# A change to a kernel

A Trainium2 kernel in raw Bass. Each change is traced through the code before it is run; then its result is given, and at the end why.

## The kernel

This version passes the check below. Parts that the changes do not touch are left out, as marked.

~~~python
import concourse.bass as bass
from concourse import mybir
from contextlib import ExitStack
fp32 = mybir.dt.float32
i32 = mybir.dt.int32
bf16 = mybir.dt.bfloat16
ALU = mybir.AluOpType
ACT = mybir.ActivationFunctionType
AX = mybir.AxisListType
P = 128
N = 3125
F = 256
E = 103125
TILES = -(-N // P)
NP = TILES * P
GROUP = 5
GROUPS = TILES // GROUP
# ... lines 18 to 22 left out
    def sb(self, name, shape, dt=fp32):
        return self.ctx.enter_context(self.nc.sbuf_tensor(f"{self.name}_{name}", shape, dt))
    def ps(self, name, shape, dt=fp32):
        return self.ctx.enter_context(self.nc.psum_tensor(f"{self.name}_{name}", shape, dt))
    def sem(self, name):
        self.sems.append(self.nc.alloc_semaphore(f"{self.name}_{name}"))
        return self.sems[-1]
# ... lines 30 to 32 left out
def rows(dram, g, n):
    return dram[bass.ds(g * n, n), :].rearrange("(t p) d -> p t d", p=P)
def across(vector, n):
    return vector.rearrange("(a n) -> a n", a=1).to_broadcast([P, n])
# ... lines 37 to 68 stand in the diff
        xn_ready = s.sem("xn_ready")
        turned = s.sem("turned")
# ... lines 71 to 126 stand in the diff
                    add_more(pool)
# ... lines 128 to 215 stand in the diff
    deep = w2 is not None
    KC = 2 if deep else MB
    halves = [(0, 3), (3, GROUP)]
    routed = len(router) == 4
    with ExitStack() as ctx:
        s = Scope(nc, ctx, name)
        ident = s.sb("ident", [P, P])
# ... lines 223 to 244 left out
        stats = s.sb("stats", [P, GROUP, 6])
        mv = s.sb("mv", [P, GROUP, 2])
        std = s.sb("std", [P, GROUP])
        rstd = s.sb("rstd", [P, GROUP])
        xn = s.sb("xn", [P, GROUP, F])
        xT = s.sb("xT", [P, 2, GROUP * P])
# ... lines 251 to 255 left out
        before = s.sb("before", [P, Ex, Ex])
# ... lines 257 to 272 left out
        const_loaded = s.sem("const_loaded")
# ... lines 274 to 279 left out
        var_ready = s.sem("var_ready")
        std_ready = s.sem("std_ready")
        xn_ready = s.sem("xn_ready")
        turned = s.sem("turned")
        xT_ready = s.sem("xT_ready")
# ... lines 285 to 298 left out
        stored = s.sem("stored")
# ... lines 300 to 325 left out
        for to, of in by_feature:
# ... lines 327 to 583 left out
PAIR = 2 * P
REGION = NP + PAIR
def sparse_moe_phase(nc, name, ident_dram, before_dram, x_dram, out_dram, sorted_dram, result_dram, router, gate, w1, act_1, b1,
                     w2, b2, w3, b3, inner_norm=None):
    Ex, _, H = w1.shape
    MB = H // P
# ... lines 590 to 592 left out
    BLOCKS = TILES + Ex
# ... lines 594 to 598 left out
        ident = s.sb("ident", [P, P])
# ... lines 600 to 621 left out
        xn = s.sb("xn", [P, TILES, F])
        second = s.sb("second", [P, TILES, F])
        stats = s.sb("stats", [P, GROUP, 6])
        mv = s.sb("mv", [P, GROUP, 2])
        std = s.sb("std", [P, GROUP])
        rstd = s.sb("rstd", [P, GROUP])
# ... lines 628 to 643 left out
        place = s.sb("place", [P, 2, TILES])
# ... lines 645 to 664 left out
        xs = s.sb("xs", [P, 2, F])
        xT = s.sb("xT", [P, 2, PAIR])
# ... lines 667 to 674 left out
        const_loaded = s.sem("const_loaded")
# ... lines 676 to 679 left out
        var_ready = s.sem("var_ready")
        std_ready = s.sem("std_ready")
        xn_ready = s.sem("xn_ready")
        turned = s.sem("turned")
        xT_ready = s.sem("xT_ready")
# ... lines 685 to 708 left out
        stored = s.sem("stored")
# ... lines 710 to 723 left out
        def tiles_of(g):
            return slice(g * GROUP, (g + 1) * GROUP)
# ... lines 726 to 874 left out
                def turn():
                    for a in range(2):
                        for k in range(2):
                            c = k * PAIR + a * P
                            last = nc.tensor.transpose(pX[:, c:c + P], xs[:, a, k * P:(k + 1) * P], ident[:])
                    last.then_inc(xs_turned, 1)
# ... lines 881 to 1108 left out
R = 8
SETS = 4
SLOTS = 64
MAIN = SLOTS // R
ALL_TILES = TILES + 3
COLS = -(-E // P)
N_EXTRA, EXTRA_BASE = 0, 1
NODE, START, DEGREE, TARGET = 0, 1, 2, 3
def order_phase(nc, name, a, key_dram, order_dram, keys_dram, perm, counts, natural, place, main_bodies):
    BLOCK = 13
    BLOCKS = COLS // BLOCK
    assert BLOCKS * BLOCK == COLS and BLOCKS % 2 == 0
    with ExitStack() as ctx:
        s = Scope(nc, ctx, name)
        key = s.sb("key", [P, COLS], i32)
        part = s.sb("part", [P, COLS], i32)
        low = s.sb("low", [P, COLS], bf16)
        high = s.sb("high", [P, COLS], bf16)
# ... lines 1127 to 1130 left out
        before = s.sb("before", [P, P])
# ... lines 1132 to 1145 left out
        degf = s.sb("degf", [P, TILES])
# ... lines 1147 to 1153 left out
        const_loaded = s.sem("const_loaded")
        pool_set = s.sem("pool_set")
        zero_set = s.sem("zero_set")
        hot_ready = [s.sem(f"hot_ready{u}") for u in range(2)]
# ... lines 1158 to 1170 left out
        with nc.Block() as block:
# ... lines 1172 to 1220 left out
            def _(dve):
# ... lines 1222 to 1278 left out
                dve.tensor_copy(degf[:], perm[:, 0:TILES, DEGREE]).then_inc(degf_ready, 1)
# ... lines 1280 to 1303 left out
HEADS = 8
HD = F // HEADS
MSG = HEADS * (HD + 1)
STATE = MSG + HEADS
EDGE = 1 + HEADS
BIG = 1e30
SCALE = float(HD) ** 0.5
ALL_BODIES = TILES * MAIN + 2 * SETS + SETS
def find_edges(nc, s, perm, edges_dram, edges):
    slot = s.sb("edge_slot", [P, SLOTS])
    degree = s.sb("edge_degree", [P, TILES])
    pen = s.sb("edge_pen", [P, GROUP, SLOTS])
    slot_set = s.sem("edge_slot_set")
    edges_loaded = [s.sem(f"edges_loaded{g}") for g in range(GROUPS)]
    def gather(pool):
        pool.iota(slot[:], [[1, SLOTS]], base=0, channel_multiplier=0, allow_small_or_imprecise_dtypes=True)\
            .then_inc(slot_set, 1)
# ... lines 1321 to 1343 stand in the diff
        q = s.sb("q", [P, TILES, F])
        got = [s.sb(f"got{k}", [P, R, 2 * F]) for k in range(SETS)]
        index = [s.sb(f"index{k}", [P, R], i32) for k in range(SETS)]
        prod = [s.sb(f"prod{v}", [P, R, HEADS, HD + 1]) for v in range(2)]
# ... lines 1348 to 1352 left out
        ident = s.sb("ident", [P, P])
# ... lines 1354 to 1358 left out
        turn = s.sb("turn", [P, ALL_BODIES])
# ... lines 1360 to 1366 left out
        const_loaded = s.sem("const_loaded")
# ... lines 1368 to 1381 left out
        stored = s.sem("stored")
        all_stored = s.sem("all_stored")
        bias = edges[:].bitcast(fp32).rearrange("p t s c -> p (t s) c")
        source = edges[:].rearrange("p t s c -> p (t s) c")
        def group_count(eng):
            return eng.value_load(groups[0:1, 0:1], min_val=1, max_val=TILES * MAIN // SETS)
        with nc.Block() as block:
            @block.sync
            def _(sp):
                sp.dma_start(ident[:], a["ident"]).then_inc(const_loaded, 16)
                sp.wait_ge(plan_ready, 1)
                with sp.Fori(0, group_count(sp)) as g:
                    for k in range(SETS):
# ... lines 1395 to 1397 left out
                        sp.wait_ge(stored, 16 * b + 32)
                        sp.dma_start(state_dram[bass.ds(t * P, P), :], out[k % 2][:]).then_inc(stored, 16)
                sp.wait_ge(stored, group_count(sp) * (16 * SETS) + 32)
                sp.sem_inc(all_stored, 1)
            @block.gpsimd
            def _(pool):
                pool.iota(number[:], [[1, ALL_BODIES]], base=0, channel_multiplier=0, allow_small_or_imprecise_dtypes=True)
                pool.drain().then_inc(number_set, 1)
                for k in range(SETS):
                    pool.sem_inc(released[k], 1)
                pool.sem_inc(out_ready, 1)
                pool.sem_inc(stored, 32)
                for k in range(TILES):
                    pool.indirect_dma_start(out=q[:, k, :], out_offset=None, in_=q_dram,
                                            in_offset=rows_at(perm[:, k, NODE:NODE + 1])).then_inc(q_loaded, 16)
# ... lines 1413 to 1533 left out
def overflow_phase(nc, name, perm, counts, edges_dram, kv_dram, q_dram, state_dram):
    with ExitStack() as ctx:
# ... lines 1536 to 1543 left out
        pen = s.sb("pen", [P, 1])
        one_edge = s.sb("one_edge", [P, EDGE], i32)
        row = s.sb("row", [P, 2 * F])
        prod = s.sb("prod", [P, F])
        score = s.sb("score", [P, 2, HEADS])
        top = s.sb("top", [P, HEADS])
        weight = s.sb("weight", [P, 2, HEADS])
# ... lines 1551 to 1559 left out
        stored = s.sem("stored")
# ... lines 1561 to 1570 left out
        with nc.Block() as block:
            @block.gpsimd
            def _(pool):
                def tile(t, n, base):
# ... lines 1575 to 1579 left out
                    with pool.Fori(0, n * R) as i:
# ... lines 1581 to 1587 left out
                        pool.indirect_dma_start(out=row[:], out_offset=None, in_=kv_dram,
                                                in_offset=rows_at(one_edge[:, 0:1])).then_inc(row_loaded, 16)
                    pool.wait_ge(tile_done, t + 1)
                    pool.sem_inc(pool_waited, 1)
                    pool.dma_start(state_dram[bass.ds(t * P, P), :], state[:]).then_inc(stored, 16)
                    pool.wait_ge(stored, t * 16 + 16)
# ... lines 1594 to 1604 left out
            def _(dve):
                sums = state[:, 0:MSG].rearrange("p (h d) -> p h d", h=HEADS)
# ... lines 1607 to 1609 left out
                def tile(t, n, base):
# ... lines 1611 to 1620 left out
                    with dve.Fori(0, n * R) as i:
# ... lines 1622 to 1651 left out
                        dve.tensor_tensor(sums[:, :, HD], sums[:, :, HD], weight[:, 0, :], ALU.add)
                        dve.drain()
                    dve.drain().then_inc(tile_done, 1)
                slots(dve, tile)
def own_rows(nc, s, loaded, state_dram, place, natural):
    raw = s.sb("raw", [P, TILES, STATE])
    degree = s.sb("degree", [P, TILES])
    inv = s.sb("inv", [P, GROUP, HEADS])
# ... lines 1660 to 1673 stand in the diff
                          inv[:].rearrange("p t (h a) -> p t h a", a=1).to_broadcast([P, GROUP, HEADS, HD]), ALU.mult)
        dve.drain().then_inc(ready, 1)
    return gather, normalize
CAP = 3e38
# ... lines 1678 to 1730 stand in the diff
        ident = s.sb("ident", [P, P])
        ident16 = s.sb("ident16", [P, P], bf16)
        iota = s.sb("iota", [P, P])
        picked = s.sb("picked", [P, 3, 2, SLOTS])
        low_c = s.sb("low_c", [P, P])
# ... lines 1736 to 1743 stand in the diff
        p_pair = [s.ps(f"p_pair{v}", [P, 2, 512]) for v in range(2)]
        p_turn = [s.ps(f"p_turn{v}", [P, 1024], bf16) for v in range(2)]
        p_slot = s.ps("p_slot", [P, 512])
        const_loaded = s.sem("const_loaded")
        pool_set = s.sem("pool_set")
# ... lines 1749 to 1755 stand in the diff
        row_turned = s.sem("row_turned")
        row_read = s.sem("row_read")
        row_stored = s.sem("row_stored")
        slab_stored = s.sem("slab_stored")
        def all_pairs(eng, run):
            with eng.Fori(0, PAIRS // 2) as two:
# ... lines 1762 to 1765 left out
        with nc.Block() as block:
            @block.sync
            def _(sp):
                sp.dma_start(ident[:], a["ident"]).then_inc(const_loaded, 16)
                def store(i, v):
                    sp.wait_ge(pairs_read, i * CHUNKS + (CHUNKS + 2))
                    sp.dma_start(weight_slabs[bass.ds(i * 2, 2), :, :].rearrange("t p n -> p t n"),
                                 weight_slab[v][:].rearrange("p (t h) n -> p t (h n)", t=2)).then_inc(slab_stored, 16)
                    sp.wait_ge(row_read, i * TURNS + (TURNS + 1))
                    sp.dma_start(count_rows[bass.ds(i * (2 * P), 2 * P), :].rearrange("(t p) n -> p t n", p=P),
                                 count_row[:].rearrange("p (t n) -> p t n", t=2)).then_inc(row_stored, 16)
                all_pairs(sp, store)
                sp.wait_ge(slab_stored, 16 * PAIRS + 32)
                sp.wait_ge(row_stored, 16 * PAIRS + 16)
            @block.gpsimd
# ... lines 1781 to 1787 stand in the diff
            @block.vector
            def _(dve):
                dve.wait_ge(const_loaded, 16)
                dve.wait_ge(pool_set, 1)
                dve.tensor_copy(ident16[:], ident[:])
# ... lines 1793 to 1795 left out
                def across_tiles(v, n, m):
                    return v.rearrange("p (n a) -> p n a", a=1).to_broadcast([P, n, m])
                def counting(n, m):
                    return iota[:, 0:m].rearrange("p (a m) -> p a m", a=1).to_broadcast([P, n, m])
                def pick(i):
                    dve.tensor_copy(picked[:], slots[:, :, bass.ds(i * 2, 2), :]).then_inc(slots_picked, 1)
                def build(i, v):
                    dve.wait_ge(slots_turned, i + 1)
                    pick(i + 1)
# ... lines 1805 to 1822 stand in the diff
            @block.tensor
            def _(pe):
                pe.wait_ge(ident_ready, 1)
                def turn_slots(i):
                    pe.wait_ge(slots_picked, i + 1)
                    for j in range(3):
                        last = nc.tensor.transpose(p_slot[:, j * P:(j + 1) * P],
# ... lines 1830 to 1843 stand in the diff
                        pe.wait_ge(row_read, i * TURNS + max(t, 1))
                        for b in range(t * CHUNK, min(t * CHUNK + CHUNK, BOTH)):
                            last = nc.tensor.transpose(p_turn[t % 2][:, b % CHUNK * P:(b % CHUNK + 1) * P],
# ... lines 1847 to 1850 left out
            @block.scalar
            def _(act):
# ... lines 1853 to 1859 stand in the diff
                        act.activation(weight_slab[v][:, :, at].rearrange("p n (b r) -> p n b r", b=2),
                                       of[:, BOTH:2 * BOTH], ACT.Copy).then_inc(pairs_read, 1)
                    act.wait_ge(row_stored, i * 16 + 16)
                    for t in range(TURNS):
                        act.wait_ge(row_turned, i * TURNS + (t + 1))
                        b0, b1 = t * CHUNK, min(t * CHUNK + CHUNK, BOTH)
                        act.activation(count_row[:, b0 * P:b1 * P], p_turn[t % 2][:, 0:(b1 - b0) * P], ACT.Copy)\
                            .then_inc(row_read, 1)
                act.sem_inc(pairs_read, 2)
                all_pairs(act, read)
def spill_phase(nc, name, perm, counts, src_dram, weight_dram, count_table, weight_table):
    with ExitStack() as ctx:
# ... lines 1872 to 1875 left out
        part = s.sb("part", [P, 1], i32)
# ... lines 1877 to 1881 left out
        source = s.sb("source", [P, 1], i32)
        weight = s.sb("weight", [P, 1])
# ... lines 1884 to 1888 left out
        source_loaded = s.sem("source_loaded")
        weight_loaded = s.sem("weight_loaded")
# ... lines 1891 to 1893 left out
        def rows_at(ap):
            return bass.IndirectOffsetOnAxis(ap=ap, axis=0)
        def slots(eng, body):
# ... lines 1897 to 1905 left out
        with nc.Block() as block:
            @block.gpsimd
            def _(pool):
                def tile(t, n, base):
                    with pool.Fori(0, n * R) as i:
                        at = base * R + i + 1
                        pool.wait_ge(edge_ready, at)
                        pool.sem_inc(pool_waited, 1)
                        pool.indirect_dma_start(out=source[:], out_offset=None, in_=src_dram,
                                                in_offset=rows_at(edge[:, 0:1])).then_inc(source_loaded, 16)
                        pool.indirect_dma_start(out=weight[:], out_offset=None, in_=weight_dram,
                                                in_offset=rows_at(edge[:, 0:1])).then_inc(weight_loaded, 16)
                        pool.wait_ge(cells_ready, at)
                        pool.sem_inc(pool_waited, 1)
# ... lines 1920 to 1969 left out
def edge_phase(nc, name, rows_dram, cells_of, x_dram, out_dram, numbers_dram):
    HEADS = 2
    HD = F // HEADS
    C = HD + 1
    PER = 512 // C
    PASSES = 3
    BLOCKS = -(-TILES // PASSES)
    BANKS = -(-BLOCKS * HEADS // PER)
    row = rows_dram.shape[1]
# ... lines 1979 to 1993 left out
        inv = s.sb("inv", [P, BLOCKS * HEADS])
        none = s.sb("none", [P, BLOCKS * HEADS])
        low = s.sb("low", [P, BLOCKS * HEADS * HD])
# ... lines 1997 to 2014 left out
        stored = s.sem("stored")
# ... lines 2016 to 2151 left out
        bias = s.sb("bias", [P, F])
# ... lines 2153 to 2161 left out
        stored = s.sem("stored")
# ... lines 2163 to 2200 left out
def mix_phase(nc, name, src_dram, dst_dram, table, x_dram, out_dram):
    HEADS = 4
    HD = F // HEADS
    row = table.shape[1]
    with ExitStack() as ctx:
# ... lines 2206 to 2222 left out
        stored = s.sem("stored")
        with nc.Block() as block:
# ... lines 2225 to 2250 left out
            def _(dve):
                for g in range(GROUPS):
# ... lines 2253 to 2262 left out
                    dve.tensor_tensor(score[:, t, :], score[:, t, :], by_tile(top[:, t]), ALU.subtract).then_inc(shifted, 1)
# ... lines 2264 to 2282 left out
def build_program(nc, a, out):
    def dram(name, shape, dt=fp32):
        return nc.dram_tensor(name, shape, dt, kind="Internal").ap()
    ident = a["ident"]
# ... lines 2287 to 2290 left out
    xs = [a["x"]] + [dram(f"x{i}", (NP, F)) for i in range(1, 8)]
# ... lines 2292 to 2301 left out
    with nc.sbuf_tensor("perm", [P, ALL_TILES, 4], i32) as perm, \
            nc.sbuf_tensor("counts", [1, ALL_TILES * 2], i32) as counts, \
            nc.sbuf_tensor("main_bodies", [P, TILES], fp32) as main_bodies, \
            nc.sbuf_tensor("place", [P, TILES], i32) as place, \
            nc.sbuf_tensor("natural", [P, TILES, 2], i32) as natural:
        order_phase(nc, "order", a, a["dst_key"], order, sort_keys, perm, counts, natural, place, main_bodies)
        with nc.sbuf_tensor("edges", [P, TILES, SLOTS, EDGE], i32) as edges:
            projection_phase(nc, "qkv", ident, xs[0], [a["L0_gnn_Wk"], a["L0_gnn_Wv"], a["L0_gnn_Wq"]], [kv, q],
# ... lines 2310 to 2322 stand in the diff
        ffn1(nc, a, xs[3], xs[4])
        projection_phase(nc, "h", ident, xs[4], [a["L2_gnn_W"]], [h], bias_dram=a["L2_gnn_b"],
                         dots=((a["L2_gnn_a_src"], 2), (a["L2_gnn_a_dst"], 2)))
        edge_phase(nc, "gnn2", h, count_rows, xs[4], xs[5], numbers)
        projection_phase(nc, "ffn2", ident, xs[5], [a["L2_ffn_weight"]], [xs[6]], res_dram=xs[5],
                         bias_dram=a["L2_ffn_bias"])
        projection_phase(nc, "hw", ident, xs[6], [a["L3_gnn_W"]], [hw])
        slab_phase(nc, "gnn3", hw, weight_slabs, xs[6], xs[7], a["L3_gnn_b"])
    ffn3(nc, a, xs[7], out, by_expert, by_block)
def lay_out(inputs):
    import numpy as np
    a = {k: np.asarray(v) for k, v in inputs.items()}
    def padded(v, n, value=0):
        return np.concatenate([v, np.full((n - v.shape[0],) + v.shape[1:], value, v.dtype)])
    spare = E + 2 * P
    a["x"] = padded(a["x"], NP)
    a["dst_key"] = padded(a["dst"], COLS * P, 4095)
    for k in ("src", "dst", "edge_weight"):
# ... lines 2341 to 2346 stand in the diff
    a["L1_gnn_attn_r"] = a["L1_gnn_attn_r"].reshape(F)
    a["L2_gnn_W"] = a["L2_gnn_W"].reshape(F, F).T
    a["L2_gnn_b"] = a["L2_gnn_b"].reshape(F)
# ... lines 2350 to 2368 left out
~~~

## The check

Each version is built for the chip and then run in the instruction-level simulator with its race detector on. The run must end, and the outputs must be finite and agree with the reference within bounds. A version can fail by a data race, a semaphore race, a deadlock, NaN or inf, wrong values, a read of memory that it has not written, or a refusal by the build. The simulator fills memory that was never written with NaN and refuses most reads of bytes that still belong to an earlier tile.

## Change 1, to the kernel above

~~~diff
--- before.py
+++ after.py
@@ -37,32 +37,34 @@
 def rows_at(ap):
     return bass.IndirectOffsetOnAxis(ap=ap, axis=0)
 def projection_phase(nc, name, ident_dram, a_dram, w_drams, out_drams, res_dram=None, bias_dram=None,
-                     layernorm=True, dots=(), beside=None, normalize=None):
+                     dots=(), beside=None, normalize=None):
     nout = sum(w.shape[1] for w in w_drams)
     row = sum(o.shape[1] for o in out_drams)
-    cuts = [(n, min(n + 512, nout)) for n in range(0, nout, 512)]
+    cuts = [(n, min(n + 512, row)) for n in range(0, row, 512)]
+    own_res = res_dram is not None and res_dram is not a_dram
     with ExitStack() as ctx:
         s = Scope(nc, ctx, name)
         ident = s.sb("ident", [P, P])
-        w = s.sb("w", [P, 2, nout])
-        bias = s.sb("bias", [P, nout]) if bias_dram is not None else None
+        w = s.sb("w", [P, 2, row])
+        bias = s.sb("bias", [P, row]) if bias_dram is not None else None
         dotv = [s.sb(f"dotv{i}", [P, F]) for i in range(len(dots))]
-        a = s.sb("a", [P, GROUP, F])
-        res = s.sb("res", [P, GROUP, F]) if res_dram is not None else None
+        a = s.sb("a", [P, TILES, F]) if not normalize else None
+        res = s.sb("res", [P, TILES, F]) if own_res else a
         stats = s.sb("stats", [P, GROUP, 6])
         mv = s.sb("mv", [P, GROUP, 2])
         std = s.sb("std", [P, GROUP])
         rstd = s.sb("rstd", [P, GROUP])
         epsb = s.sb("epsb", [P, 1])
-        xn = s.sb("xn", [P, GROUP, F]) if layernorm or normalize else a
-        xT = s.sb("xT", [P, GROUP, 2, P])
-        prod = s.sb("prod", [P, F])
-        og = s.sb("og", [P, GROUP, row])
+        xn = [s.sb(f"xn{v}", [P, GROUP, F]) for v in range(2)]
+        xT = [s.sb(f"xT{v}", [P, GROUP, 2, P]) for v in range(2)]
+        prod = s.sb("prod", [P, F]) if dots else None
+        og = [s.sb(f"og{v}", [P, GROUP, row]) for v in range(2)]
         tp = s.ps("tp", [P, 3 * 512])
         po = [s.ps(f"po{i}", [P, 1024]) for i in range(2)]
         const_loaded = s.sem("const_loaded")
+        folded = s.sem("folded")
         eps_set = s.sem("eps_set")
-        a_loaded = s.sem("a_loaded")
+        a_loaded = [s.sem(f"a_loaded{g}") for g in range(GROUPS)]
         res_loaded = s.sem("res_loaded")
         var_ready = s.sem("var_ready")
         std_ready = s.sem("std_ready")
@@ -71,56 +73,44 @@
         xT_ready = s.sem("xT_ready")
         product_ready = s.sem("product_ready")
         tile_out = s.sem("tile_out")
-        stored = [s.sem(f"stored{i}") for i in range(len(out_drams))]
+        stored = [s.sem(f"stored{v}") for v in range(2)]
         n_const = 1 + len(w_drams) + (bias is not None) + len(dots)
-        add_more, vector_more, vector_group = beside(s) if beside else (None, None, None)
+        add_more, vector_group = beside(s) if beside else (None, None)
         gather_rows, normalize_group = normalize(s, a_loaded) if normalize else (None, None)
-        def load(sp, g):
-            if not normalize:
-                sp.dma_start(a[:], rows(a_dram, g, GROUP * P)).then_inc(a_loaded, 16)
-        def load_res(sp, g):
-            if res is not None:
-                sp.dma_start(res[:], rows(res_dram, g, GROUP * P)).then_inc(res_loaded, 16)
-        def store(sp, g):
-            at = 0
-            for i, o in enumerate(out_drams):
-                sp.dma_start(rows(o, g, GROUP * P), og[:, :, at:at + o.shape[1]]).then_inc(stored[i], 16)
-                at += o.shape[1]
+        def tiles_of(g):
+            return slice(g * GROUP, (g + 1) * GROUP)
         with nc.Block() as block:
             @block.sync
             def _(sp):
+                def load(g):
+                    if not normalize:
+                        sp.dma_start(a[:, tiles_of(g), :], rows(a_dram, g, GROUP * P)).then_inc(a_loaded[g], 16)
+                load(0)
                 sp.dma_start(ident[:], ident_dram).then_inc(const_loaded, 16)
                 at = 0
                 for m in w_drams:
                     sp.dma_start(w[:, :, at:at + m.shape[1]], m.rearrange("(k p) n -> p k n", p=P))\
                         .then_inc(const_loaded, 16)
                     at += m.shape[1]
-                if bias is not None:
-                    sp.dma_start(bias[:], across(bias_dram, nout)).then_inc(const_loaded, 16)
                 for v, (vec, _) in zip(dotv, dots):
                     sp.dma_start(v[:], across(vec, F)).then_inc(const_loaded, 16)
-                load(sp, 0)
-                load_res(sp, 0)
-                with sp.Fori(0, GROUPS - 1) as g:
-                    if not normalize:
-                        sp.wait_ge(turned, g + 1)
-                    load(sp, g + 1)
-                    sp.wait_ge(tile_out, GROUP * g + GROUP + 1)
-                    load_res(sp, g + 1)
-                    store(sp, g)
-                sp.wait_ge(tile_out, GROUP * GROUPS + 1)
-                store(sp, GROUPS - 1)
-                for i in range(len(out_drams)):
-                    sp.wait_ge(stored[i], 16 * GROUPS + 16)
+                if bias is not None:
+                    sp.dma_start(bias[:, 0:nout], across(bias_dram, nout)).then_inc(const_loaded, 16)
+                for g in range(1, GROUPS):
+                    load(g)
+                if own_res:
+                    sp.dma_start(res[:], res_dram.rearrange("(t p) d -> p t d", p=P)).then_inc(res_loaded, 16)
+                for g in range(GROUPS):
+                    sp.wait_ge(tile_out, GROUP * g + GROUP)
+                    at = 0
+                    for o in out_drams:
+                        sp.dma_start(rows(o, g, GROUP * P), og[g % 2][:, :, at:at + o.shape[1]]).then_inc(stored[g % 2], 16)
+                        at += o.shape[1]
+                for v in range(2):
+                    sp.wait_ge(stored[v], 16 * len(out_drams) * len(range(v, GROUPS, 2)))
             @block.gpsimd
             def _(pool):
                 pool.memset(epsb[:], EPS).then_inc(eps_set, 1)
-                for sem in (xT_ready, product_ready, tile_out):
-                    pool.sem_inc(sem, 1)
-                if normalize:
-                    pool.sem_inc(turned, 1)
-                for sem in stored:
-                    pool.sem_inc(sem, 16)
                 if gather_rows:
                     gather_rows(pool)
                 if add_more:
@@ -128,88 +118,117 @@
             @block.scalar
             def _(act):
                 act.wait_ge(eps_set, 1)
-                with act.Fori(0, GROUPS) as g:
-                    if layernorm:
+                for g in range(GROUPS):
+                    if not normalize:
                         act.wait_ge(var_ready, g + 1)
                         act.activation(std[:], mv[:, :, 1], ACT.Sqrt, bias=epsb[:, 0:1]).then_inc(std_ready, 1)
-                    act.wait_ge(turned, g + (2 if normalize else 1))
-                    act.wait_ge(product_ready, GROUP * g + 1)
-                    act.activation(xT[:].rearrange("p t k n -> p (t k n)"), tp[:, 0:2 * GROUP * P],
+                    act.wait_ge(turned, g + 1)
+                    if g >= 2:
+                        act.wait_ge(product_ready, GROUP * (g - 1))
+                    act.activation(xT[g % 2][:].rearrange("p t k n -> p (t k n)"), tp[:, 0:2 * GROUP * P],
                                    ACT.Copy).then_inc(xT_ready, 1)
             @block.tensor
             def _(pe):
-                pe.wait_ge(const_loaded, 16 * n_const)
-                with pe.Fori(0, GROUPS) as g:
-                    if layernorm or normalize:
-                        pe.wait_ge(xn_ready, g + 1)
-                    else:
-                        pe.wait_ge(a_loaded, 16 * g + 16)
-                    pe.wait_ge(xT_ready, g + 1)
+                def turn(g):
+                    pe.wait_ge(xn_ready, g + 1)
+                    if g >= 1:
+                        pe.wait_ge(xT_ready, g)
                     for t in range(GROUP):
                         for k in range(2):
                             c = (t * 2 + k) * P
-                            last = nc.tensor.transpose(tp[:, c:c + P], xn[:, t, k * P:(k + 1) * P], ident[:])
+                            last = nc.tensor.transpose(tp[:, c:c + P], xn[g % 2][:, t, k * P:(k + 1) * P], ident[:])
                     last.then_inc(turned, 1)
-                    pe.wait_ge(xT_ready, g + 2)
-                    for t in range(GROUP):
-                        pe.wait_ge(tile_out, GROUP * g + max(t, 1))
-                        for n0, n1 in cuts:
-                            for k in range(2):
-                                last = nc.tensor.matmul(po[t % 2][:, n0:n1], xT[:, t, k, :], w[:, k, n0:n1],
-                                                        start=(k == 0), stop=(k == 1))
-                        last.then_inc(product_ready, 1)
+                def product(g, t):
+                    at = g * GROUP + t
+                    if at >= 2:
+                        pe.wait_ge(tile_out, at - 1)
+                    for n0, n1 in cuts:
+                        for k in range(2):
+                            last = nc.tensor.matmul(po[at % 2][:, n0:n1], xT[g % 2][:, t, k, :], w[:, k, n0:n1],
+                                                    start=(k == 0), stop=(k == 1))
+                    last.then_inc(product_ready, 1)
+                pe.wait_ge(const_loaded, 16 * n_const)
+                turn(0)
+                if dots:
+                    pe.wait_ge(folded, 1)
+                for g in range(GROUPS):
+                    pe.wait_ge(xT_ready, g + 1)
+                    product(g, 0)
+                    product(g, 1)
+                    if g + 1 < GROUPS:
+                        turn(g + 1)
+                    for t in range(2, GROUP):
+                        product(g, t)
             @block.vector
             def _(dve):
+                def fold():
+                    at = nout
+                    for v, (_, heads) in zip(dotv, dots):
+                        for of in [w[:, k, :] for k in range(2)] + ([bias] if bias is not None else []):
+                            dve.tensor_tensor(prod[:], of[:, 0:F], v[:], ALU.mult)
+                            dve.drain()
+                            dve.tensor_reduce(of[:, at:at + heads], prod[:].rearrange("p (h d) -> p h d", h=heads),
+                                              AX.X, ALU.add)
+                            dve.drain()
+                        at += heads
+                    dve.drain().then_inc(folded, 1)
+                def measure(g):
+                    dve.wait_ge(a_loaded[g], 16)
+                    for t in range(GROUP):
+                        dve.bn_stats(stats[:, t, :], a[:, g * GROUP + t, :])
+                    dve.drain()
+                    for t in range(GROUP):
+                        last = dve.bn_aggr(mv[:, t, :], stats[:, t, :])
+                    last.then_inc(var_ready, 1)
+                def scale(g):
+                    if g >= 2:
+                        dve.wait_ge(turned, g - 1)
+                    if normalize:
+                        normalize_group(dve, g, xn[g % 2], xn_ready)
+                        return
+                    dve.wait_ge(std_ready, g + 1)
+                    dve.reciprocal(rstd[:], std[:])
+                    dve.drain()
+                    for t in range(GROUP):
+                        last = dve.tensor_scalar(xn[g % 2][:, t, :], a[:, g * GROUP + t, :], mv[:, t, 0:1], rstd[:, t:t + 1],
+                                                 ALU.subtract, ALU.mult)
+                    last.then_inc(xn_ready, 1)
+                def take(g, t):
+                    at = g * GROUP + t
+                    dve.wait_ge(product_ready, at + 1)
+                    if t == 0 and g >= 2:
+                        dve.wait_ge(stored[g % 2], 16 * len(out_drams) * (g // 2))
+                    src, to = po[at % 2][:, 0:row], og[g % 2][:, t, :]
+                    if bias is None and res is not None and res_dram is not None:
+                        dve.tensor_tensor(to, src, res[:, at, :], ALU.add).then_inc(tile_out, 1)
+                    elif bias is None:
+                        dve.tensor_copy(to, src).then_inc(tile_out, 1)
+                    elif res_dram is not None:
+                        dve.tensor_tensor(to, src, bias[:], ALU.add)
+                        dve.drain()
+                        dve.tensor_tensor(to, to, res[:, at, :], ALU.add).then_inc(tile_out, 1)
+                    else:
+                        dve.tensor_tensor(to, src, bias[:], ALU.add).then_inc(tile_out, 1)
+                if not normalize:
+                    measure(0)
+                    scale(0)
+                else:
+                    scale(0)
                 dve.wait_ge(const_loaded, 16 * n_const)
-                with dve.Fori(0, GROUPS) as g:
-                    if layernorm:
-                        dve.wait_ge(a_loaded, 16 * g + 16)
-                        for t in range(GROUP):
-                            dve.bn_stats(stats[:, t, :], a[:, t, :])
-                        dve.drain()
-                        for t in range(GROUP):
-                            last = dve.bn_aggr(mv[:, t, :], stats[:, t, :])
-                        last.then_inc(var_ready, 1)
-                        dve.wait_ge(std_ready, g + 1)
-                        dve.reciprocal(rstd[:], std[:])
-                        dve.drain()
-                        for t in range(GROUP):
-                            last = dve.tensor_scalar(xn[:, t, :], a[:, t, :], mv[:, t, 0:1], rstd[:, t:t + 1],
-                                                     ALU.subtract, ALU.mult)
-                        last.then_inc(xn_ready, 1)
-                    if normalize:
-                        dve.wait_ge(turned, g + 1)
-                        normalize_group(dve, g, xn, xn_ready)
-                    if res is not None:
-                        dve.wait_ge(res_loaded, 16 * g + 16)
-                    for i in range(len(out_drams)):
-                        dve.wait_ge(stored[i], 16 * g + 16)
-                    for t in range(GROUP):
-                        dve.wait_ge(product_ready, GROUP * g + t + 2)
-                        src = po[t % 2][:, 0:nout]
-                        out = og[:, t, 0:nout]
-                        if bias is not None:
-                            dve.tensor_tensor(out, src, bias[:], ALU.add)
-                            if res is not None:
-                                dve.drain()
-                                dve.tensor_tensor(out, out, res[:, t, :], ALU.add)
-                        elif res is not None:
-                            dve.tensor_tensor(out, src, res[:, t, :], ALU.add)
-                        else:
-                            dve.tensor_copy(out, src)
-                        at = nout
-                        for v, (_, heads) in zip(dotv, dots):
-                            dve.drain()
-                            dve.tensor_tensor(prod[:], out, v[:], ALU.mult)
-                            dve.drain()
-                            dve.tensor_reduce(og[:, t, at:at + heads],
-                                              prod[:].rearrange("p (h d) -> p h d", h=heads), AX.X, ALU.add)
-                            at += heads
-                        dve.drain().then_inc(tile_out, 1)
+                if dots:
+                    fold()
+                if own_res:
+                    dve.wait_ge(res_loaded, 16)
+                for g in range(GROUPS):
+                    if g + 1 < GROUPS and not normalize:
+                        measure(g + 1)
+                    take(g, 0)
+                    if g + 1 < GROUPS:
+                        scale(g + 1)
+                    for t in range(1, GROUP):
+                        take(g, t)
                     if vector_group:
                         vector_group(dve, g)
-                if vector_more:
-                    vector_more(dve)
 def moe_phase(nc, name, ident_dram, x_dram, out_dram, router, gate, w1, hidden_act, w2, w3, b3, inner_norm=None):
     Ex, _, H = w1.shape
     MB = H // P
@@ -1321,23 +1340,23 @@
         for k in range(TILES):
             pool.indirect_dma_start(out=edges[:, k].rearrange("p s c -> p (s c)"), out_offset=None, in_=edges_dram,
                                     in_offset=rows_at(perm[:, k, START:START + 1])).then_inc(edges_loaded[k // GROUP], 16)
-    def compute(dve):
-        dve.tensor_copy(degree[:], perm[:, 0:TILES, DEGREE])
-        dve.wait_ge(slot_set, 1)
+    def compute(dve, g):
+        if g == 0:
+            dve.tensor_copy(degree[:], perm[:, 0:TILES, DEGREE])
+            dve.wait_ge(slot_set, 1)
+            dve.drain()
+        mine = slice(g * GROUP, (g + 1) * GROUP)
+        dve.tensor_tensor(pen[:], slot[:].rearrange("p (a s) -> p a s", a=1).to_broadcast([P, GROUP, SLOTS]),
+                          degree[:, mine].rearrange("p (t a) -> p t a", a=1).to_broadcast([P, GROUP, SLOTS]), ALU.is_ge)
         dve.drain()
-        for g in range(GROUPS):
-            mine = slice(g * GROUP, (g + 1) * GROUP)
-            dve.tensor_tensor(pen[:], slot[:].rearrange("p (a s) -> p a s", a=1).to_broadcast([P, GROUP, SLOTS]),
-                              degree[:, mine].rearrange("p (t a) -> p t a", a=1).to_broadcast([P, GROUP, SLOTS]), ALU.is_ge)
-            dve.drain()
-            dve.tensor_scalar(pen[:], pen[:], -BIG, None, ALU.mult)
-            dve.drain()
-            dve.wait_ge(edges_loaded[g], 16 * GROUP)
-            bias = edges[:].bitcast(fp32)[:, mine, :, 1:EDGE]
-            dve.tensor_tensor(bias, bias, pen[:].rearrange("p t (s a) -> p t s a", a=1).to_broadcast([P, GROUP, SLOTS, HEADS]),
-                              ALU.add)
-            dve.drain()
-    return gather, compute, None
+        dve.tensor_scalar(pen[:], pen[:], -BIG, None, ALU.mult)
+        dve.drain()
+        dve.wait_ge(edges_loaded[g], 16 * GROUP)
+        bias = edges[:].bitcast(fp32)[:, mine, :, 1:EDGE]
+        dve.tensor_tensor(bias, bias, pen[:].rearrange("p t (s a) -> p t s a", a=1).to_broadcast([P, GROUP, SLOTS, HEADS]),
+                          ALU.add)
+        dve.drain()
+    return gather, compute
 def attention_phase(nc, name, a, perm, main_bodies, edges, kv_dram, q_dram, state_dram):
     with ExitStack() as ctx:
         s = Scope(nc, ctx, name)
@@ -1660,14 +1679,15 @@
     def gather(pool):
         for k in range(TILES):
             pool.indirect_dma_start(out=raw[:, k, :], out_offset=None, in_=state_dram[0:NP, :],
-                                    in_offset=rows_at(place[:, k:k + 1])).then_inc(loaded, 16)
+                                    in_offset=rows_at(place[:, k:k + 1])).then_inc(loaded[k // GROUP], 16)
     def normalize(dve, g, to, ready):
-        dve.tensor_scalar(degree[:], natural[:, :, 1], 0.0, None, ALU.is_gt)
-        dve.wait_ge(loaded, 16 * TILES)
-        sums = raw[:, bass.ds(g * GROUP, GROUP), 0:MSG].rearrange("p t (h d) -> p t h d", h=HEADS)
+        if g == 0:
+            dve.tensor_scalar(degree[:], natural[:, :, 1], 0.0, None, ALU.is_gt)
+        dve.wait_ge(loaded[g], 16 * GROUP)
+        sums = raw[:, g * GROUP:(g + 1) * GROUP, 0:MSG].rearrange("p t (h d) -> p t h d", h=HEADS)
         dve.reciprocal(inv[:], sums[:, :, :, HD])
         dve.drain()
-        dve.tensor_tensor(inv[:], inv[:], degree[:, bass.ds(g * GROUP, GROUP)].rearrange("p (t a) -> p t a", a=1)
+        dve.tensor_tensor(inv[:], inv[:], degree[:, g * GROUP:(g + 1) * GROUP].rearrange("p (t a) -> p t a", a=1)
                           .to_broadcast([P, GROUP, HEADS]), ALU.mult)
         dve.drain()
         dve.tensor_tensor(to[:].rearrange("p t (h d) -> p t h d", h=HEADS), sums[:, :, :, 0:HD],
@@ -1678,53 +1698,53 @@
 TABLE_TILES = TILES + 1
 SLOT_TILES = TABLE_TILES + 2
 NOWHERE = 999.0
-def find_slots(nc, s, natural, src_dram, weight_dram, slots):
+def find_slots(nc, s, natural, links_dram, slots):
     low, high, weight = slots[:, 0], slots[:, 1], slots[:, 2]
     slot = s.sb("slot", [P, SLOTS])
     degf = s.sb("degf", [P, TILES])
-    source = s.sb("source", [P, TILES, SLOTS], i32)
+    link = s.sb("link", [P, TILES, SLOTS, 2], i32)
     part = s.sb("part", [P, TILES, SLOTS], i32)
     valid = s.sb("valid", [P, TILES, SLOTS])
     slot_set = s.sem("slot_set")
-    source_loaded = s.sem("source_loaded")
-    weight_loaded = s.sem("weight_loaded")
+    link_loaded = s.sem("link_loaded")
     real = slice(0, TILES)
     def gather(pool):
         pool.iota(slot[:], [[1, SLOTS]], base=0, channel_multiplier=0, allow_small_or_imprecise_dtypes=True)\
             .then_inc(slot_set, 1)
-        for to, of, sem in ((source, src_dram, source_loaded), (weight, weight_dram, weight_loaded)):
-            for k in range(TILES):
-                pool.indirect_dma_start(out=to[:, k, :], out_offset=None, in_=of,
-                                        in_offset=bass.IndirectOffsetOnAxis(ap=natural[:, k, 0:1], axis=0))\
-                    .then_inc(sem, 16)
-    def compute(dve):
-        dve.tensor_copy(degf[:], natural[:, :, 1])
-        dve.memset(low[:, TILES:SLOT_TILES, :], NOWHERE)
-        dve.memset(high[:, TILES:SLOT_TILES, :], 0.0)
-        dve.memset(weight[:, TILES:SLOT_TILES, :], 0.0)
-        dve.drain()
-        dve.wait_ge(slot_set, 1)
-        dve.tensor_tensor(valid[:], slot[:].rearrange("p (a s) -> p a s", a=1).to_broadcast([P, TILES, SLOTS]),
-                          degf[:].rearrange("p (t a) -> p t a", a=1).to_broadcast([P, TILES, SLOTS]), ALU.is_lt)
-        dve.wait_ge(source_loaded, 16 * TILES)
-        dve.tensor_scalar(part[:], source[:], P - 1, None, ALU.bitwise_and)
-        dve.drain()
-        dve.tensor_copy(low[:, real, :], part[:])
-        dve.drain()
-        dve.tensor_scalar(part[:], source[:], 7, None, ALU.logical_shift_right)
-        dve.scalar_tensor_tensor(low[:, real, :], low[:, real, :], -NOWHERE, valid[:], ALU.add, ALU.mult)
-        dve.drain()
-        dve.tensor_copy(high[:, real, :], part[:])
-        dve.tensor_scalar(low[:, real, :], low[:, real, :], NOWHERE, None, ALU.add)
-        dve.wait_ge(weight_loaded, 16 * TILES)
-        dve.drain()
-    return gather, compute, None
+        for k in range(TILES):
+            pool.indirect_dma_start(out=link[:, k].rearrange("p s c -> p (s c)"), out_offset=None, in_=links_dram,
+                                    in_offset=rows_at(natural[:, k, 0:1])).then_inc(link_loaded, 16)
+    def compute(dve, g):
+        if g == 0:
+            dve.tensor_copy(degf[:], natural[:, :, 1])
+            dve.memset(low[:, TILES:SLOT_TILES, :], NOWHERE)
+            dve.memset(high[:, TILES:SLOT_TILES, :], 0.0)
+            dve.memset(weight[:, TILES:SLOT_TILES, :], 0.0)
+            dve.drain()
+            dve.wait_ge(slot_set, 1)
+            dve.tensor_tensor(valid[:], slot[:].rearrange("p (a s) -> p a s", a=1).to_broadcast([P, TILES, SLOTS]),
+                              degf[:].rearrange("p (t a) -> p t a", a=1).to_broadcast([P, TILES, SLOTS]), ALU.is_lt)
+        if g == GROUPS - 2:
+            dve.wait_ge(link_loaded, 16 * TILES)
+            dve.tensor_scalar(part[:], link[:, :, :, 0], P - 1, None, ALU.bitwise_and)
+            dve.drain()
+            dve.tensor_copy(low[:, real, :], part[:])
+            dve.drain()
+            dve.tensor_scalar(part[:], link[:, :, :, 0], 7, None, ALU.logical_shift_right)
+            dve.scalar_tensor_tensor(low[:, real, :], low[:, real, :], -NOWHERE, valid[:], ALU.add, ALU.mult)
+            dve.drain()
+            dve.tensor_copy(high[:, real, :], part[:])
+            dve.tensor_scalar(low[:, real, :], low[:, real, :], NOWHERE, None, ALU.add)
+            dve.tensor_copy(weight[:, real, :], link[:].bitcast(fp32)[:, :, :, 1])
+            dve.drain()
+    return gather, compute
 def table_phase(nc, name, a, slots, count_rows, weight_slabs):
     CHUNK = 8
     CHUNKS = P // CHUNK
     PAIRS = TABLE_TILES // 2
     BOTH = 2 * TILES
     HALF = CHUNK // 2
+    AHEAD = 4
     TURNS = -(-BOTH // CHUNK)
     with ExitStack() as ctx:
         s = Scope(nc, ctx, name)
@@ -1736,8 +1756,8 @@
         second = s.sb("second", [P, 1])
         high_c = s.sb("high_c", [P, P])
         w_c = s.sb("w_c", [P, P])
-        hot = [s.sb(f"hot{v}", [P, CHUNK, P]) for v in range(2)]
-        spread = s.sb("spread", [P, P, 2 * BOTH])
+        hot = [s.sb(f"hot{b}", [P, CHUNK, P]) for b in range(AHEAD)]
+        spread = [s.sb(f"spread{b}", [P, CHUNK, 2 * BOTH]) for b in range(AHEAD)]
         count_slab = s.sb("count_slab", [P, BOTH, P], bf16)
         count_row = s.sb("count_row", [P, BOTH * P])
         weight_slab = [s.sb(f"weight_slab{v}", [P, BOTH, P]) for v in range(2)]
@@ -1749,7 +1769,7 @@
         ident_ready = s.sem("ident_ready")
         slots_picked = s.sem("slots_picked")
         slots_turned = s.sem("slots_turned")
-        spread_ready = s.sem("spread_ready")
+        slots_read = s.sem("slots_read")
         hot_ready = s.sem("hot_ready")
         pairs_summed = s.sem("pairs_summed")
         pairs_read = s.sem("pairs_read")
@@ -1781,7 +1801,7 @@
             def _(pool):
                 pool.iota(iota[:], [[1, P]], base=0, channel_multiplier=0, allow_small_or_imprecise_dtypes=True)
                 pool.drain().then_inc(pool_set, 1)
-                pool.sem_inc(pairs_summed, 2)
+                pool.sem_inc(pairs_summed, AHEAD)
                 pool.sem_inc(row_read, 1)
                 pool.sem_inc(row_stored, 16)
                 pool.sem_inc(slab_stored, 32)
@@ -1805,18 +1825,17 @@
                     dve.tensor_copy(low_c[:], p_slot[:, 0:P])
                     dve.tensor_scalar(high_c[:], p_slot[:, P:2 * P], second[:, 0:1], None, ALU.add)
                     dve.tensor_copy(w_c[:], p_slot[:, 2 * P:3 * P])
-                    dve.drain()
-                    dve.wait_ge(pairs_summed, i * CHUNKS + 2)
-                    dve.tensor_tensor(spread[:, :, 0:BOTH], across_tiles(high_c[:], P, BOTH), counting(P, BOTH),
-                                      ALU.is_equal)
-                    dve.drain()
-                    dve.tensor_tensor(spread[:, :, BOTH:2 * BOTH], spread[:, :, 0:BOTH], across_tiles(w_c[:], P, BOTH),
-                                      ALU.mult)
-                    dve.drain().then_inc(spread_ready, 1)
+                    dve.drain().then_inc(slots_read, 1)
                     for c in range(CHUNKS):
+                        at = slice(c * CHUNK, (c + 1) * CHUNK)
+                        to = spread[c % AHEAD]
                         dve.wait_ge(pairs_summed, i * CHUNKS + (c + 1))
-                        dve.tensor_tensor(hot[c % 2][:], across_tiles(low_c[:, c * CHUNK:(c + 1) * CHUNK], CHUNK, P),
-                                          counting(CHUNK, P), ALU.is_equal).then_inc(hot_ready, 1)
+                        dve.tensor_tensor(to[:, :, 0:BOTH], across_tiles(high_c[:, at], CHUNK, BOTH), counting(CHUNK, BOTH),
+                                          ALU.is_equal)
+                        dve.tensor_tensor(hot[c % AHEAD][:], across_tiles(low_c[:, at], CHUNK, P), counting(CHUNK, P), ALU.is_equal)
+                        dve.drain()
+                        dve.tensor_tensor(to[:, :, BOTH:2 * BOTH], to[:, :, 0:BOTH], across_tiles(w_c[:, at], CHUNK, BOTH),
+                                          ALU.mult).then_inc(hot_ready, 1)
                     dve.drain()
                 pick(0)
                 all_pairs(dve, build)
@@ -1830,14 +1849,14 @@
                                                    picked[:, j].rearrange("p t s -> p (t s)"), ident[:])
                     last.then_inc(slots_turned, 1)
                 def sum_pairs(i, v):
-                    pe.wait_ge(spread_ready, i + 1)
+                    pe.wait_ge(slots_read, i + 1)
                     turn_slots(i + 1)
                     for c in range(CHUNKS):
                         pe.wait_ge(hot_ready, i * CHUNKS + (c + 1))
                         pe.wait_ge(pairs_read, i * CHUNKS + (c + 1))
                         for r in range(CHUNK):
                             at = p_pair[c % 2][:, r // HALF, r % HALF * 2 * BOTH:(r % HALF + 1) * 2 * BOTH]
-                            last = nc.tensor.matmul(at, hot[c % 2][:, r, :], spread[:, c * CHUNK + r, :], start=True, stop=True)
+                            last = nc.tensor.matmul(at, hot[c % AHEAD][:, r, :], spread[c % AHEAD][:, r, :], start=True, stop=True)
                         last.then_inc(pairs_summed, 1)
                     pe.wait_ge(pairs_read, i * CHUNKS + (CHUNKS + 2))
                     for t in range(TURNS):
@@ -1853,7 +1872,7 @@
                 def read(i, v):
                     act.wait_ge(slab_stored, i * 16 + 16)
                     for c in range(CHUNKS):
-                        act.wait_ge(pairs_summed, i * CHUNKS + (c + 3))
+                        act.wait_ge(pairs_summed, i * CHUNKS + (c + (AHEAD + 1)))
                         at = slice(c * CHUNK, (c + 1) * CHUNK)
                         of = p_pair[c % 2][:, :, 0:HALF * 2 * BOTH].rearrange("p b (r n) -> p n b r", r=HALF)
                         act.activation(count_slab[:, :, at].rearrange("p n (b r) -> p n b r", b=2), of[:, 0:BOTH], ACT.Copy)
@@ -2310,13 +2329,13 @@
                              beside=lambda s: find_edges(nc, s, perm, a["edges"], edges))
             attention_phase(nc, "gnn0", a, perm, main_bodies, edges, kv, q, state)
         overflow_phase(nc, "over", perm, counts, a["edges"], kv, q, state)
-        projection_phase(nc, "wo", ident, None, [a["L0_gnn_Wo"]], [xs[1]], res_dram=xs[0], layernorm=False,
+        projection_phase(nc, "wo", ident, None, [a["L0_gnn_Wo"]], [xs[1]], res_dram=xs[0],
                          normalize=lambda s, loaded: own_rows(nc, s, loaded, state, place, natural))
         ffn0(nc, a, xs[1], xs[2], by_expert, by_block)
         with nc.sbuf_tensor("slots", [P, 3, SLOT_TILES, SLOTS], fp32) as slots:
             projection_phase(nc, "xt", ident, xs[2], [a["L1_gnn_weight"]], [xt],
                              dots=((a["L1_gnn_attn_l"], 4), (a["L1_gnn_attn_r"], 4)),
-                             beside=lambda s: find_slots(nc, s, natural, a["src"], a["edge_weight"], slots))
+                             beside=lambda s: find_slots(nc, s, natural, a["links"], slots))
             table_phase(nc, "tables", a, slots, count_rows, weight_slabs)
         spill_phase(nc, "spill", perm, counts, a["src"], a["edge_weight"], count_table, weight_table)
         mix_phase(nc, "gnn1", a["src"], a["dst"], xt, xs[2], xs[3])
@@ -2341,6 +2360,7 @@
         a[k] = padded(a[k].reshape(E, 1), spare)
     attributes = np.ascontiguousarray(a.pop("edge_attr_8"))
     a["edges"] = np.concatenate([a["src"], padded(attributes.view(np.int32), spare)], axis=1)
+    a["links"] = np.concatenate([a["src"], a["edge_weight"].view(np.int32)], axis=1)
     for k in ("q", "k", "v", "o"):
         a[f"L0_gnn_W{k}"] = a[f"L0_gnn_W{k}"].T
     a["L1_gnn_attn_l"] = a["L1_gnn_attn_l"].reshape(F)
~~~

### Trace

**Step 1, inventory.**
- Projection signature and buffers: `layernorm` goes. `w` and `bias` widen to `row`. `a` and `res` hold 25 tiles. `xn`, `xT` and `og` double. `a_loaded` becomes 5 semaphores, `stored` becomes 2, and `folded` is new.
- Sync and gpsimd: all loads are issued early, stores alternate by `g % 2`, and the presets are removed.
- Scalar, tensor, vector: static loops; `turn(g+1)` sits between products; `fold`, `measure`, `scale` and `take` are new.
- `find_edges` and `find_slots`: compute runs per group; `link` is one gathered table of pairs.
- `own_rows`: waits per group.
- Table phase: `hot` and `spread` get 4 slots, `slots_read` replaces `spread_ready`, and `pairs_summed` is preset to 4.
- Callers and `lay_out`: `links` is added.

**Step 2, space.** With `nout = row = 768` for qkv, large terms per partition are: `edges` 57600, `a` 25600, `xn` 10240, `xT` 10240, `og` 30720, `w` 6144. That is about 141 KB, far below 208 KiB. In `wo`, `raw` is 25·272·4 = 27200 beside a `res` of 25600, with a much smaller `og`. Tables: `spread` falls from 51200 to 12800 and `hot` rises from 8192 to 16384. PSUM remains 3 + 4 banks in the projection. Each cut stays within 512 columns: 0:512 and 512:768, or one cut of about 264.

**Step 3, loads and names.** Can `measure(g)` read early? `dve.wait_ge(a_loaded[g], 16)` is met by one full DMA on its own semaphore. In `wo`, `a` is None, but `measure` is skipped; `own_res` is true, since `a_dram` is None and `xs[0]` is not. `dve.wait_ge(res_loaded, 16)` precedes the takes. In ffn2 `res` is `a`, which is never overwritten. In qkv `res` is also `a`, but `res_dram is not None` is false, so the copy branch runs.

**Step 4, fold.** `w[:, k, at:at+heads]` becomes the head-wise sum of `w` times the vector, so x·W·v is the former dot by associativity. For `h`, `bias` is in the list too, so its extra columns are written before `bias[:]` is read at full `row`. Is `prod` read stale or overwritten early? A drain follows both the multiply and the reduce. The PE reads `w` only after `pe.wait_ge(folded, 1)`. Calls without dots have no extra columns if `row` equals `nout`; some DRAM shapes are left out, but the earlier `og` wrote only `nout` columns there as well.

**Step 5, turn and copy buffers.** At g=2, `scale` waits `turned >= 1`, so group 0 has left `xn[0]`; at g=4 it waits 3, so group 2 is done. `turn(g)` waits `xT_ready >= g`, so the scalar copy of g-1 has left `tp`. The scalar copy at g=2 waits `product_ready >= 5`, at g=4 for 15: groups 0..2 are finished before `xT[0]` is rewritten.

**Step 6, products.** `product` at 2 waits `tile_out >= 1`, at 12 for 11, at 24 for 23. Each time tile at-2 has left the same `po`. The increment is on the final DVE instruction; in the bias-and-residual form a drain separates it from the PSUM read. No bank overlap between engines follows.

**Step 7, single statistics buffers.** Does `measure(1)` overwrite `mv` while `scale(0)` reads it? Its bn_stats are followed by `dve.drain()` before bn_aggr, so the tensor_scalars are finished. `stats` is rewritten only after the drain inside the preceding `scale`. `std`: the next Sqrt waits `var_ready`, incremented after the reciprocal was drained. `rstd` also has measure's drain before its next write.

**Step 8, stores.** g=2 waits `stored[0] >= 16*n*1`, g=3 the same on `stored[1]`, g=4 waits `16*n*2`. Could later DMAs fill the count? The Trainium skill's DMA page warns of two in-flight DMAs on one semaphore. Group g+2's stores need its `tile_out`, which follows the DVE wait for every earlier store of that parity; DMAs of one group are awaited as a total. Final totals are 3 and 2 groups.

**Step 9, cycle check.** PE runs product(g,0), product(g,1), then turn(g+1). DVE runs measure(g+1), take(g,0), scale(g+1), take(g,1). product(g,1) needs `tile_out >= 5g`, reached in the prior group. turn(g+1) needs scale(g+1), which needs only take(g,0) and the scalar's Sqrt. The scalar's copy of g needs turn(g), already done. At g=4 no turn is requested. PE's wait for `folded` follows turn(0), and fold needs no product. The graph advances.

**Step 10, beside parts.** `find_edges` drains after each group before `pen` is reused; its degree copy is drained at g=0. `find_slots` handles g=0 and g=3. `valid` is followed by a drain at g=3 before use. `link_loaded >= 400` covers all 25 gathers. Each gather fills 128 words from rows of 2, the form already used with rows of 9. Word 1 is the float weight by bit view; a copy of `link[:].bitcast(fp32)` restores it in `weight` with the same values. Spare tiles come from the memsets. `links` is joined from two padded one-column arrays; `src` is already joined with int32 data in `edges`.

**Step 11, own_rows.** `loaded[k // GROUP]` gets 5·16 = 80, exactly the wait. `degree` is written at g=0 and a drain stands before its read. `inv` has the closing drain before reuse.

**Step 12, tables.** Global chunk j waits `pairs_summed >= j+1` with preset 4: j=0 and j=3 pass at once, j=4 needs one real sum, so slot 0 was consumed. 16 chunks divide by 4, so slots continue across pairs. The scalar's c+5 means c+1 real sums. PE's `pairs_read` preset of 2 still fits two `p_pair` buffers. Is `hot` complete when `hot_ready` rises? It is written before the drain, and the increment is on the later multiply. The first half of `spread` is drained too. `low_c`, `high_c`, `w_c` are rewritten after build's final drain. `slots_read` follows the drained reads of `p_slot`, so `turn_slots(i+1)` may overwrite it; pick(i+1) has already been issued, so no cycle. The preset of 4 is one increment and cannot mingle with a PE increment, because DVE passes its first wait only after it.

**Step 13, weighing.** No fault remains. The riskiest new access is the reuse of `og[g % 2]`, closed by `dve.wait_ge(stored[g % 2], ...)`; next is the folded `w`, closed by `folded`. Residual risk is in the unseen DRAM shapes and the left-out callers. The forecast is a pass.

Verdict before the run: it passes the check (chance of passing: 88 in 100).

### Result

The version passed the check. It also gave the right result on a Trainium2 chip.

## Why change 1 passed

A near version failed with a semaphore race:

~~~text
SemaphoreRace: DVE (I-822) waits for semaphore $116 qkv_stored >= 32, which can be met by SP (I-397) (incremented it to 16), SP (I-398) (incremented it to 32) and also by SP (I-400) (incremented it to 48), SP (I-401) (incremented it to 64): on hardware the wait may pass after either.
~~~

From that version to this one:

~~~diff
--- before.py
+++ after.py
@@ -74,5 +74,5 @@
         product_ready = s.sem("product_ready")
         tile_out = s.sem("tile_out")
-        stored = s.sem("stored")
+        stored = [s.sem(f"stored{v}") for v in range(2)]
         n_const = 1 + len(w_drams) + (bias is not None) + len(dots)
         add_more, vector_group = beside(s) if beside else (None, None)
@@ -105,7 +105,8 @@
                     at = 0
                     for o in out_drams:
-                        sp.dma_start(rows(o, g, GROUP * P), og[g % 2][:, :, at:at + o.shape[1]]).then_inc(stored, 16)
+                        sp.dma_start(rows(o, g, GROUP * P), og[g % 2][:, :, at:at + o.shape[1]]).then_inc(stored[g % 2], 16)
                         at += o.shape[1]
-                sp.wait_ge(stored, 16 * GROUPS * len(out_drams))
+                for v in range(2):
+                    sp.wait_ge(stored[v], 16 * len(out_drams) * len(range(v, GROUPS, 2)))
             @block.gpsimd
             def _(pool):
@@ -197,5 +198,5 @@
                     dve.wait_ge(product_ready, at + 1)
                     if t == 0 and g >= 2:
-                        dve.wait_ge(stored, 16 * len(out_drams) * (g - 1))
+                        dve.wait_ge(stored[g % 2], 16 * len(out_drams) * (g // 2))
                     src, to = po[at % 2][:, 0:row], og[g % 2][:, t, :]
                     if bias is None and res is not None and res_dram is not None:
~~~

The place most easily broken is the reuse of `og[g % 2]` at group 2. The sync engine issues the stores of groups 0 and 1 with no wait for the first to finish, so both can be in flight.

In the near version both added to one `stored`. For `qkv`, with two outputs, the wait at g=2 was 16·2·(2−1) = 32. SP (I-397) and (I-398) could meet it, and so could (I-400) and (I-401), most likely the stores of group 1. The wait therefore did not prove that `og[0]` had been read out.

Here the stores go to `.then_inc(stored[g % 2], 16)` and DVE waits `dve.wait_ge(stored[g % 2], 16 * len(out_drams) * (g // 2))`. At g=2 only group 0's two stores can have touched `stored[0]`. Group 2's stores need `tile_out` of at least 15, which DVE reaches only after that wait. At g=4 the value is 64, all of groups 0 and 2; at g=3 it is 32 on `stored[1]`.

The deciding rule is in the message: different increments must not be able to meet one wait. The DMA skill page agrees that completion is not FIFO per issuing engine and that in-flight slots need their own semaphores. The kernel before the change used one `og` and waited for each group's stores before refilling it.

The trace in hindsight. The forecast was right. Step 8 decided it: it asked whether later DMAs could fill the count and closed this with the parity semaphores, the very fault of the near version.

Step 9 is false in "which needs only take(g,0) and the scalar's Sqrt". `scale(g+1)` also waits `turned` of at least g once g+1 is 2 or more, and with `normalize` it waits `loaded[g+1]` at 80 instead of the Sqrt. These are met by `turn(g-1)` and by the Pool gathers, so no cycle arises.

Step 4 left some DRAM shapes open; the pass settles that they fit in this build. Step 13 names those shapes and the unseen callers as its remaining risk.

To carry over. When an output buffer is doubled and its stores are no longer awaited one group at a time, check whether a later group's store can add to the semaphore while ordered neither after the wait for the earlier one nor after the increments which that wait counts; a semaphore per buffer slot closes this when the next store of that slot follows the wait.
